# A change to a kernel

A Trainium2 kernel in raw Bass. Each change is traced through the code before it is run; then its result is given, and at the end why.

## The inputs

From the reference program:

~~~python
kernel_name = 'mk_flamingo_gated_d2_seqx_r4_c6ae40'
~~~

The reference program's inputs, by name, type and shape:

~~~text
x: float32 [16, 128, 512]
ctx_512: float32 [16, 128, 128]
g_xattn: float32 [2]
g_ffn: float32 [2]
L0_xattn_Wq: float32 [2048, 512]
L0_xattn_w_kc_q: float32 [16, 128, 384]
L0_xattn_w_kc_kv: float32 [16, 128, 128]
L0_xattn_W_qr: float32 [16, 384, 64]
L0_xattn_W_kr: float32 [16, 128, 64]
L0_xattn_Wo: float32 [512, 2048]
L0_ffn_Wr: float32 [512, 8]
L0_ffn_br: float32 [8]
L0_ffn_W1: float32 [512, 2048]
L0_ffn_b1: float32 [2048]
L0_ffn_W2: float32 [2048, 512]
L0_ffn_b2: float32 [512]
L0_ffn_A1: float32 [8, 16, 512]
L0_ffn_B1: float32 [8, 2048, 16]
L0_ffn_A2: float32 [8, 16, 2048]
L0_ffn_B2: float32 [8, 512, 16]
L1_xattn_Wq: float32 [512, 512]
L1_xattn_Wkv_expand: float32 [1024, 128]
L1_xattn_Wout: float32 [512, 512]
L1_ffn_U: float32 [8, 512, 64]
L1_ffn_V: float32 [8, 64, 512]
L1_ffn_W1: float32 [512, 512]
L1_ffn_b1: float32 [512]
L1_ffn_W2: float32 [512, 8]
L1_ffn_b2: float32 [8]
~~~

## The kernel

This version passes the check below. Parts that the changes do not touch are left out, as marked.

~~~python
from contextlib import ExitStack
import numpy as np
import concourse.bass as bass
from concourse import mybir
ALU = mybir.AluOpType
ACT = mybir.ActivationFunctionType
AX = mybir.AxisListType.X
F32 = mybir.dt.float32
FR = mybir.dt.float32r
BF16 = mybir.dt.bfloat16
U32 = mybir.dt.uint32
NT = 2048
D = 512
NM = 4
# ... lines 15 to 21 left out
class Queue:
    def __init__(self, sem):
        self.sem, self.ops, self.held = sem, [], []
    def wait(self, *ops):
        self.held += flat(ops)
    def do(self, fn, *waits):
        ws = self.held + flat(waits)
        self.held = []
        for w in ws:
            w.marked = True
        op = Op(self, fn, ws)
        self.ops.append(op)
        return op
# ... lines 35 to 54 left out
class DmaQueue(Queue):
# ... lines 56 to 58 left out
    def do(self, fn, *waits):
        n = len(self.ops)
        back = [self.ops[n - len(self.sems)]] if n >= len(self.sems) else []
        op = super().do(fn, *waits, back)
        op.sem, op.val = self.sems[n % len(self.sems)], 16 * (n // len(self.sems) + 1)
        return op
# ... lines 65 to 84 left out
class Buf:
    def __init__(self, ap):
        self.ap, self.free = ap, []
class Ring:
    def __init__(self, bufs):
        self.bufs, self.n = bufs, 0
    def take(self):
        b = self.bufs[self.n % len(self.bufs)]
        self.n += 1
        return b
def build(nc, i, out):
    ctx = ExitStack()
    with ctx:
        def sem(name):
            return ctx.enter_context(nc.semaphore(name))
        def sb(name, shape, dt, st=None):
            return (st or ctx).enter_context(nc.sbuf_tensor(name, shape, dt))
        PE, DVE, AC, PL = (Queue(sem(n)) for n in ("s_pe", "s_dve", "s_act", "s_pool"))
        SP = DmaQueue([sem(f"s_dma{k}") for k in range(NDS)])
        bank = [Buf(ctx.enter_context(nc.psum_tensor(f"bank{k}", [128, 512], F32))) for k in range(8)]
        AR = sb("AR", [128, 32768], FR)
        XT0 = sb("XT0", [128, 4096], FR)
        STG = sb("STG", [128, 3456], F32)
        XR = sb("XR", [128, 5, 512], F32)
        ident = sb("ident", [128, 128], F32)
        g4 = sb("g4", [128, 4], F32)
        tg = sb("tg", [128, 4], F32)
        mhalf = sb("mhalf", [128, 4], F32)
        st6 = sb("st6", [128, 4, 6], F32)
# ... lines 114 to 136 stand in the diff
        xr = Ring([Buf(XR[:, k, :]) for k in range(5)])
        slots = [Buf(STG[:, 512 * k:512 * k + 512]) for k in range(6)]
        def load(dst, src, *waits):
            return SP.do(lambda e: e.dma_start(dst, src), *waits)
        def mm(o, w, x, start, stop, *waits):
            return PE.do(lambda e: e.matmul(o, w, x, start=start, stop=stop, skip_group_check=True), *waits)
        def mm3(o, w, x, start, stop, *waits):
            mm(o, w[1], x[0], start, False, *waits)
            mm(o, w[0], x[1], False, False)
            return mm(o, w[0], x[0], False, stop)
        def tr(o, x, *waits):
            return PE.do(lambda e: e.transpose(o, x, ident[:, :]), *waits)
        def act(o, x, func, *waits, **kw):
            return AC.do(lambda e: e.activation(o, x, func, **kw), *waits)
        def tt(q, o, a, b, op, *waits):
            return q.do(lambda e: e.tensor_tensor(out=o, in0=a, in1=b, op=op), *waits)
        def ts(q, o, a, s1, s2, op0, op1, *waits):
            if op1 is None:
                return q.do(lambda e: e.tensor_scalar(out=o, in0=a, scalar1=s1, scalar2=None, op0=op0), *waits)
            return q.do(lambda e: e.tensor_scalar(out=o, in0=a, scalar1=s1, scalar2=s2, op0=op0, op1=op1), *waits)
        def stt(q, o, a, s, b, op0, op1, *waits):
            return q.do(lambda e: e.scalar_tensor_tensor(out=o, in0=a, scalar=s, in1=b, op0=op0, op1=op1), *waits)
        def copy(q, o, x, *waits):
            if q is AC:
                return act(o, x, ACT.Copy, *waits)
            return q.do(lambda e: e.tensor_copy(o, x), *waits)
        def red(o, x, op, *waits):
            return DVE.do(lambda e: e.tensor_reduce(out=o, in_=x, axis=AX, op=op), *waits)
        def recip(o, x, *waits):
            return DVE.do(lambda e: e.reciprocal(o, x), *waits)
        def split(hq, lq, hi, lo, x, *waits):
            h = copy(hq, hi, x, *waits)
            return tt(lq, lo, x, hi.bitcast(F32), ALU.subtract, h)
        def bc(ap, n):
            return ap.unsqueeze(2).to_broadcast([128, ap.shape[1], n])
        def wsplit(slot, src, n, hi, lo, *free, hq=None, rearr=None):
            raw = slot.ap[:, 0:n]
            ld = load(raw, src, slot.free)
            rv = rearr(raw) if rearr else raw
            op = split(hq or PL, PL, hi, lo, rv, ld, free)
            slot.free = [op]
            return op
# ... lines 179 to 181 left out
        o_tg = act(tg[:, :], g4[:, :], ACT.Tanh, ld_g)
        PE.wait(ld_id)
        XTs = {0: Buf(XT0)}
# ... lines 185 to 187 left out
        def ln_pre(ph, m, tb):
            par, t = (4 * ph + m) % 2, 4 * m + tb
            b = xr.take()
            ld = load(b.ap, xs[ph][128 * t:128 * t + 128, :], b.free, stored[ph][t])
            a1 = DVE.do(lambda e: e.bn_stats(st6[:, tb, :], b.ap), ld)
            a2 = DVE.do(lambda e: e.bn_aggr(mv[:, par, tb, :], st6[:, tb, :]), a1)
# ... lines 194 to 196 left out
        def ln_norm(ph, m, tb):
            par = (4 * ph + m) % 2
# ... lines 199 to 201 left out
        def ln_turn(ph, m, tb, xt, ring):
            b, a5 = lns.pop((ph, m, tb))
            k = ring.take()
            for c in range(4):
                o = tr(k.ap[:, 128 * c:128 * c + 128], b.ap[:, 128 * c:128 * c + 128], k.free if c == 0 else None, a5)
            b.free = [o]
            v = xt.ap[:, :].rearrange("p (h c t) -> p h c t", h=2, c=4)[:, :, :, 128 * tb:128 * tb + 128]
            kv_ = k.ap[:, :].rearrange("p (c t) -> p c t", c=4)
            lo = split(AC, DVE, v[:, 0], v[:, 1], kv_, o, xt.free)
            k.free = [lo]
            if tb == 3:
                xt.ready = lo
                xt.free = []
            return lo
        def xh(xt, c, sl=None):
            v = xt.ap[:, :].rearrange("p (h c t) -> p h c t", h=2, c=4)
            if sl is None:
                return v[:, 0, c, :], v[:, 1, c, :]
            return v[:, 0, c, sl], v[:, 1, c, sl]
        def last_ops():
            return [q.ops[-1] for q in (PE, DVE, AC, PL) if q.ops]
        def barrier():
            w = last_ops()
            for q in (DVE, AC, PL, SP):
# ... lines 226 to 247 stand in the diff
        ld_cs = load(cs[:, :, :], i["cs"])
        fr = {"kvc": [], "kvr": [], "tB": [], "KVT": [], "KVL": [], "Q": [], "K": [], "Pb": [[], []],
              "PT": [[], []], "CT": [[], []], "Msb": [], "sm": [[], []]}
        rd = {}
        def kv_rope(m):
            ld = load(kvc[:, :, :], i["ctx"][512 * m:512 * m + 512, :].rearrange("(b l) d -> l b d", b=4), fr["kvc"])
            cb = cs[:, 0, :].unsqueeze(1).to_broadcast([128, 4, 128])
            sl = cs[:, 1, 0:64].unsqueeze(1).to_broadcast([128, 4, 64])
            sr = cs[:, 1, 64:128].unsqueeze(1).to_broadcast([128, 4, 64])
            a = tt(PL, kvr[:, :, :], kvc[:, :, :], cb, ALU.mult, ld, ld_cs, fr["kvr"])
            b = tt(PL, tB[:, :, 0:64], kvc[:, :, 64:128], sl, ALU.mult, fr["tB"])
            c = tt(PL, tB[:, :, 64:128], kvc[:, :, 0:64], sr, ALU.mult)
            d = tt(PL, kvr[:, :, :], kvr[:, :, :], tB[:, :, :], ALU.add, a, b, c)
            fr["kvc"], fr["tB"] = [c], [d]
            return d
        def kv_turn(d):
            k = ring4.take()
# ... lines 265 to 284 left out
        sBA = Buf(STG[:, 1024:1280])
# ... lines 286 to 327 left out
        def p1_q(u):
            m, p = divmod(u, 8)
            xt = XTs[m % 2]
# ... lines 331 to 353 left out
        def p1_scores(u):
            ks, ns = [ring4.take(), ring4.take()], []
# ... lines 356 to 362 left out
            for j in range(2):
                S = sm[:, j, :]
                mx = red(S[:, 0:4], ks[j].ap[:, :].rearrange("p (b l) -> p b l", b=4), ALU.max, o, fr["sm"][j])
                nbs.append(ts(DVE, S[:, 0:4], S[:, 0:4], -1.0, None, ALU.mult, None, mx))
            for j in range(2):
                S, k = sm[:, j, :], ks[j]
# ... lines 369 to 392 left out
        def p1_pv(u, pts):
# ... lines 394 to 396 left out
            for half in range(2):
# ... lines 398 to 406 left out
                h_, l_ = CT[:, 512 * half:512 * half + 512], CT[:, 1024 + 512 * half:1536 + 512 * half]
                l = split(AC, DVE, h_, l_, k.ap[:, :], o, fr["CT"][half])
                k.free = [l]
                out_.append(l)
            if p == 7:
                fr["KVL"] = [o]
            return out_
        def p1_wo(u, cts, half):
            m, p = divmod(u, 8)
            for b in (2 * half, 2 * half + 1):
                for j in range(2):
                    n = 2 * b + j
                    s, s2 = slice(128 * n, 128 * n + 128), slice(1024 + 128 * n, 1152 + 128 * n)
                    o = mm3(bank[b].ap[:, :], (CT[:, s], CT[:, s2]), AREG[p]["G"][j], p == 0 and j == 0, p == 7 and j == 1,
                            (bank[b].free if p == 0 else None, cts[b // 2], AREG[p]["Gready"]) if j == 0 else None)
                if b % 2 == 1:
                    fr["CT"][b // 2] = [o]
                if p == 7:
# ... lines 425 to 465 stand in the diff
            a = act(rt[:, :, :], rt[:, :, :], ACT.Exp, a)
            a = red(S(1), rt[:, :, :], ALU.add, a)
            a = recip(S(1), S(1), a)
            a = tt(DVE, rt[:, :, :], rt[:, :, :], bc(S(1), 8), ALU.mult, a)
            bs = [DVE.do(lambda e, tb=tb: e.max(m8[:, tb, :], rt[:, tb, :]), a) for tb in range(4)]
# ... lines 471 to 529 stand in the diff
            ln_turn(0, 0, tb, XTs[0], ring4)
            if tb == 1:
                e = prep_a(0, lds)
        kv_turn(d0)
        kv_split(d0)
        wk = Buf(Pb[:, 0:1024])
        ldk = load(wk.ap, i["WkrT"])
        hi, lo = halves(WKR, 1024)
        rd["WKR"] = split(PL, PL, hi, lo, wk.ap, ldk)
        fr["Pb"] = [[rd["WKR"]], [rd["WKR"]]]
        prep_b(0, lds, e)
        NU = 32
        ns_, pts_, cts_ = {}, {}, {}
        kvd = {0: d0}
        p2ptr = [0]
        for u in range(NU + 3):
            m, p = divmod(u, 8)
            nl = None
            ph, nm = (0, m + 1) if m + 1 < NM else (1, 0)
# ... lines 549 to 553 left out
            if 1 <= u <= NU:
                ns_[u - 1] = p1_scores(u - 1)
            if u < NU:
                p1_q(u)
                p1_k(u)
            if u >= 3:
                p1_wo(u - 3, cts_.pop(u - 3), 1)
            if nl is not None:
                prep_b(u + 1, nl, ne)
            if 2 <= u <= NU + 1:
                cts_[u - 2] = p1_pv(u - 2, pts_.pop(u - 2))
                if (u - 2) % 8 == 7 and (u - 2) // 8 + 1 < NM:
                    kv_split(kvd[(u - 2) // 8 + 1])
            if u < NU and p == 7 and m + 1 < NM:
                kv_turn(kvd[m + 1])
            if u < NU and 3 <= p <= 6:
                ln_turn(ph, nm, p - 3, XTs[nm % 2], ring4)
            if u < NU and 2 <= p <= 5:
# ... lines 572 to 620 stand in the diff
            k = ringZ.take()
            zb[F] = k
            h1, l1 = FB[f][0], FB[f][1]
            for c in range(4):
                s = slice(128 * c, 128 * c + 128)
                o = mm3(k.ap[:, :], (h1[:, s], l1[:, s]), xh(xt, c), c == 0, False,
                        (k.free, xt.ready, fready[f]) if c == 0 else None)
            if f == 15:
                xt.free = [o]
# ... lines 630 to 641 stand in the diff
            k.free = [g2]
            H = AHf[F % 2]
            fr_ = ahfree[F % 2]
            s1 = split(DVE, DVE, H[0], H[1], a1b, g1, fr_)
            s2 = split(DVE, DVE, H[2], H[3], a2b, g2)
            t = tt(DVE, a2b, a2b, rbc, ALU.mult, s2, rd["rbc"])
            t = tt(DVE, a2b, a2b, a1b, ALU.add, t)
            f2["a1"] = [t, s1]
            s3 = split(DVE, DVE, H[4], H[5], a2b, t)
            f2["a2"] = [s3]
            if f == 15:
                f2["rbc"] = [t]
            return s2, s3
        def stCu(F, s2):
            f, H = F % 16, AHf[F % 2]
            A2 = (BA[:, F % 3, 2, :], BA[:, F % 3, 3, :])
            st, sp_ = f == 0, f == 15
            mm3(bank[4].ap[:, :], A2, (H[0], H[1]), st, sp_, s2, bank[4].free if st else None)
            o = mm3(bank[5].ap[:, :], A2, (H[2], H[3]), st, sp_, bank[5].free if st else None)
            bafree[F % 3] = [o]
            return o
        def stCm(F, s3, tbs):
            m, f = divmod(F, 16)
            H = AHf[F % 2]
            for b in tbs:
                s = slice(128 * b, 128 * b + 128)
                o = mm3(bank[b].ap[:, :], (H[4][:, s], H[5][:, s]), (FB[f][2], FB[f][3]), f == 0, False,
                        s3 if b == 0 else None, bank[b].free if f == 0 else None)
            if tbs[-1] == 3:
                ahfree[F % 2] = [o]
                if m == NM - 1:
                    flast[f] = o
        def stC(F, s2, s3):
            stCu(F, s2)
            stCm(F, s3, range(4))
# ... lines 677 to 688 stand in the diff
                sl = slice(128 * tb, 128 * tb + 128)
# ... lines 690 to 709 stand in the diff
                stored[2][t] = s_
        WV = (ar(0, 512), ar(512, 512))
        G3 = []
        for g in range(4):
            o = 1024 + 2304 * g
            G3.append(dict(Q=(ar(o, 512), ar(o + 512, 512)), K=(ar(o + 1024, 128), ar(o + 1152, 128)),
                           O=(ar(o + 1280, 512), ar(o + 1792, 512)), ready=[]))
        pieces = [("WV", i["WvT"], 512, WV, 0)]
        for g in range(4):
            last = (1024 + 2304 * (g + 1) - 1) // 2048
            pieces += [((g, "Q"), i["WqT"][g], 512, G3[g]["Q"], last), ((g, "K"), i["WkT"][g], 128, G3[g]["K"], last),
                       ((g, "O"), i["WoutT"][128 * g:128 * g + 128, :], 512, G3[g]["O"], last)]
        npc = [0]
        def p3_piece():
            key, src, n, dst, last = pieces.pop(0)
            op = wsplit(slots[npc[0] % 2], src, n, *dst, flast[last])
            npc[0] += 1
            if key == "WV":
                rd["WV"] = op
            elif key[1] == "O":
                G3[key[0]]["Oready"] = op
            else:
                G3[key[0]]["ready"].append(op)
        class Pick:
            def __init__(self, b):
# ... lines 735 to 754 stand in the diff
            if 11 <= f_ <= 14:
                ln_norm(*nxt, f_ - 11)
            if m == NM - 1 and f_ >= 6:
                for _ in range(2 if f_ % 2 else 1):
                    if pieces:
# ... lines 760 to 770 stand in the diff
                g1s[F + 1] = stA1(F + 1)
# ... lines 772 to 808 stand in the diff
        ld_cx = load(ctxb.ap.rearrange("p (b d) -> p b d", b=4), i["ctx"][0:512, :].rearrange("(b l) d -> l b d", b=4), ctxb.free)
        barrier()
        st3 = ExitStack()
        XTs[1] = Buf(AR[:, 22528:26624])
        XTs[1].free = last_ops()
        for s_ in slots[2:]:
            s_.free = last_ops()
        P3 = sb("P3", [128, 2, 2048], F32, st3)
        PT3 = sb("PT3", [128, 2048], F32, st3)
        Q3, K3 = MSK[:, 0, :], MSK[:, 1, :]
# ... lines 819 to 824 stand in the diff
        ld3 = [load(idb[:, :], i["identb"]), load(mkb[:, :], i["maskb"])]
        PE.wait(ld3)
        f3 = {"Q": [], "K": [], "V": [], "OT": [], "CXT": [], "cx": [], "P": [[[] for _ in range(4)] for _ in range(2)],
              "PT": [[], [], [], []], "sm": [[], [], [], []]}
        ring8 = Ring(bank)
        SC3 = float(1.0 / np.sqrt(np.float32(32)))
        def p3_ctx_load(m):
            b = xr.take()
            return b, load(b.ap.rearrange("p (b d) -> p b d", b=4),
                           i["ctx"][512 * m:512 * m + 512, :].rearrange("(b l) d -> l b d", b=4), b.free)
        def p3_ctx(m, xb, ld):
            k = ring8.take()
            for b in range(4):
                s = slice(128 * b, 128 * b + 128)
                o = tr(k.ap[:, s], xb.ap[:, s], (k.free, ld) if b == 0 else None)
            xb.free = [o]
            l = split(AC, DVE, CXT[:, 0, :], CXT[:, 1, :], k.ap[:, :], o, f3["CXT"])
            k.free = [l]
            rd["CXT"] = l
        def p3_v(m):
            es = []
# ... lines 846 to 853 left out
        def p3_q(u):
            m, g = divmod(u, 4)
            xt = XTs[m % 2]
# ... lines 857 to 876 left out
        def p3_scores(u):
            ks, ns = [ring8.take() for _ in range(4)], []
# ... lines 879 to 884 left out
            def largest(j):
                S, k = sm3[:, j, :], ks[j]
# ... lines 887 to 889 left out
            for j in range(4):
                k, nb = ks[j], nbs[j]
                S = sm3[:, j, :]
# ... lines 893 to 906 left out
        def p3_turn(u, ns):
            es = []
# ... lines 909 to 952 left out
        def w4_load():
            if w4:
                kind, c, hi, lo, src = w4.pop(0)
# ... lines 956 to 958 left out
        for u in range(18):
            m, g = divmod(u, 4)
            nxt = (2, m + 1, XTs[(m + 1) % 2]) if m + 1 < NM else (3, 0, XTs[0])
            tiles = ((0,), (1, 2), (3,))
            if u < 16 and g:
                for tb in tiles[g - 1]:
                    ln_norm(nxt[0], nxt[1], tb)
            if u >= 2:
                pts = p3_turn(u - 2, ns_.pop(u - 2))
            if 1 <= u <= 16:
                ns_[u - 1] = p3_scores(u - 1)
            if 0 < u < 16:
                p3_q(u)
                p3_k(u)
            if u < 16 and g:
                for tb in tiles[g - 1]:
                    ln_turn(nxt[0], nxt[1], tb, nxt[2], ring8)
            if u < 16 and g == 3 and m + 1 < NM:
                p3_ctx(m + 1, *cxl)
            if u >= 2:
# ... lines 979 to 984 stand in the diff
                for tb in tiles[g]:
                    ln_pre(nxt[0], nxt[1], tb)
            if u < 16 and g == 2 and m + 1 < NM:
                cxl = p3_ctx_load(m + 1)
            if u >= 2:
                w4_load()
        while w4:
            w4_load()
        st3.close()
        barrier()
        st4 = ExitStack()
# ... lines 996 to 999 left out
        x4ld, x4free = {}, [[] for _ in range(8)]
# ... lines 1001 to 1010 left out
        def p4_h(m):
            xt = XTs[m % 2]
            es = []
# ... lines 1014 to 1043 left out
        def ln4_pre(m, tb):
            par, t = m % 2, 4 * m + tb
            x = X4[:, 4 * (m % 2) + tb, :]
            a1 = DVE.do(lambda e: e.bn_stats(st6[:, tb, :], x), x4ld[t])
            a2 = DVE.do(lambda e: e.bn_aggr(mv[:, par, tb, :], st6[:, tb, :]), a1)
            a3 = ts(DVE, ve[:, par, tb:tb + 1], mv[:, par, tb, 1:2], EPS, None, ALU.add, None, a2)
            lns[3, m, tb] = tt(PL, rstd[:, par, tb:tb + 1], ve[:, par, tb:tb + 1], mhalf[:, 0:1], ALU.pow, a3)
        def ln4_norm(m, tb):
            par = m % 2
# ... lines 1053 to 1056 left out
        def p4_vx(m, tb, a):
            xt = XTs[m % 2]
# ... lines 1059 to 1093 left out
        for m in range(NM):
            es = p4_h(m)
# ... lines 1096 to 1102 left out
            vs, ls = {}, {}
# ... lines 1104 to 1124 left out
        def _(e):
            PE.emit(e)
        @block.vector
        def _(e):
            DVE.emit(e)
        @block.scalar
        def _(e):
            AC.emit(e)
        @block.gpsimd
        def _(e):
            PL.emit(e)
        @block.sync
        def _(e):
# ... lines 1138 to 1140 left out
def rope_tables():
    inv = (np.float32(1.0) / np.power(np.float32(10000.0), np.arange(0, 128, 2, dtype=np.float32) / np.float32(128)))
    fr = np.arange(128, dtype=np.float32)[:, None] * inv.astype(np.float32)[None, :]
# ... lines 1144 to 1146 left out
    return np.stack([cos, sin], axis=1)
def kernel(**inputs):
# ... lines 1149 to 1151 left out
    I = {k: np.asarray(v) for k, v in inputs.items()}
# ... lines 1153 to 1170 left out
    wa = np.concatenate([I["L0_ffn_A1"].transpose(2, 0, 1).reshape(D, 128), I["L0_ffn_Wr"]], axis=1)
    a["WA"] = C(wa.reshape(4, 128, 136).transpose(1, 0, 2).reshape(128, 544))
    a["br"] = rows(I["L0_ffn_br"])
    a["b1c"] = C(I["L0_ffn_b1"].reshape(16, 128).T)
    a["b2b"] = rows(I["L0_ffn_b2"])
    a["WqT"] = C(I["L1_xattn_Wq"].T.reshape(4, 128, 4, 128).transpose(2, 1, 0, 3).reshape(4, 128, 512))
    wkv = I["L1_xattn_Wkv_expand"].T
    a["WkT"] = C(wkv[:, :D].reshape(128, 4, 128).transpose(1, 0, 2))
    a["WvT"] = C(wkv[:, D:])
    a["WoutT"] = C(I["L1_xattn_Wout"].T)
    a["W1E"] = C(I["L1_ffn_W1"].reshape(4, 128, 4, 128).transpose(2, 1, 0, 3).reshape(4, 128, 512))
    a["VT"] = C(I["L1_ffn_V"].reshape(512, D).T.reshape(4, 128, 512))
    a["U"] = C(I["L1_ffn_U"].transpose(0, 2, 1).reshape(4, 128, D))
    a["W2E"] = C(I["L1_ffn_W2"].reshape(4, 128, 8).transpose(1, 0, 2))
    a["b14"] = C(I["L1_ffn_b1"].reshape(4, 128).T)
    a["b24"] = rows(I["L1_ffn_b2"])
    a["ident"] = np.eye(128, dtype=np.float32)
# ... lines 1188 to 1196 stand in the diff
    for name, v in a.items():
        arrays[f"in_{name}_dram"] = v
        aps[name] = nc.dram_tensor(f"in_{name}_dram", v.shape, mybir.dt.from_np(v.dtype), kind="ExternalInput").ap()
    out = nc.dram_tensor("out_0_dram", (NT, D), F32, kind="ExternalOutput").ap()
    build(nc, aps, out)
    r = run_bass_kernel_spmd(nc, [arrays], core_ids=[0])
    return r.results[0]["out_0_dram"].reshape(16, 128, D)
~~~

## The check

Each version is built for the chip and then run in the instruction-level simulator with its race detector on. The run must end, and the outputs must be finite and agree with the reference within bounds. A version can fail by a data race, a semaphore race, a deadlock, NaN or inf, wrong values, a read of memory that it has not written, or a refusal by the build. The simulator fills memory that was never written with NaN and refuses most reads of bytes that still belong to an earlier tile.

## Change 1, to the kernel above

~~~diff
--- before.py
+++ after.py
@@ -114,23 +114,37 @@
         mv = sb("mv", [128, 2, 4, 2], F32)
         ve = sb("ve", [128, 2, 4], F32)
         rstd = sb("rstd", [128, 2, 4], F32)
-        TM = sb("TM", [128, 4, 512], FR)
+        st12 = ExitStack()
         MSK = sb("MSK", [128, 2, 512], F32)
         rt = sb("rt", [128, 4, 8], F32)
         m8 = sb("m8", [128, 4, 8], F32)
         ix = sb("ix", [128, 4, 8], U32)
         ixf = rt
-        mA = sb("mA", [128, 4, 8], F32)
-        mB = sb("mB", [128, 4, 8], F32)
-        mR = sb("mR", [128, 4, 8], F32)
+        MM = sb("MM", [128, 4, 24], F32)
+        mA, mB, mR = MM[:, :, 0:8], MM[:, :, 8:16], MM[:, :, 16:24]
         brb = sb("brb", [128, 8], F32)
         io8 = sb("io8", [128, 8], F32)
         b1c = sb("b1c", [128, 16], F32)
-        sc = sb("sc", [128, 6, 4], F32)
+        sc = sb("sc", [128, 4, 4], F32)
         w1c = sb("w1c", [128, 2, 4], F32)
-        WAB = sb("WAB", [128, 2112], FR)
+        w12c = sb("w12c", [128, 2, 4], F32)
+        TM = sb("TM", [128, 4, 512], FR, st12)
+        WAB = sb("WAB", [128, 2112], FR, st12)
+        SEL = sb("SEL", [128, 4, 128], FR, st12)
+        with ExitStack() as st1:
+            PT = sb("PT", [128, 2048], FR, st1)
+            Pb = sb("Pb", [128, 1024], F32, st1)
+            CT = sb("CT", [128, 2048], FR, st1)
+            cs = sb("cs", [128, 2, 128], F32, st1)
+            Msb = sb("Msb", [128, 128], F32, st1)
+            sm = sb("sm", [128, 4, 8], F32, st1)
+            sb("gap", [128, 608], F32, st1)
+            Q = sb("Q", [128, 512], F32, st1)
+            K = sb("K", [128, 512], F32, st1)
+            kvr = sb("kvr", [128, 4, 128], F32, st1)
+        AH = sb("AH", [128, 6144], FR, st12)
+        BA = sb("BA", [128, 3, 4, 128], FR, st12)
         WAh, WAl, B2h, B2l = WAB[:, 0:544], WAB[:, 544:1088], WAB[:, 1088:1600], WAB[:, 1600:2112]
-        selm = STG[:, 3328:3456]
         scr = [nc.dram_tensor(f"scr{k}", [NT, D], F32, kind="Internal").ap() for k in range(3)]
         xs = [i["x"], scr[0], scr[1], scr[2], out]
         stored = [[None] * 16 for _ in range(5)]
@@ -226,22 +240,12 @@
                 q.wait([x for x in w if x.eng is not q])
         def ar(o, n):
             return AR[:, o:o + n]
-        st1 = ExitStack()
         XTs[1] = Buf(AR[:, 26624:30720])
         KVT = AR[:, 30720:31744]
         KVL = AR[:, 31744:32768]
         WKR = AR[:, 24576:26624]
-        PT = sb("PT", [128, 2048], FR, st1)
-        CT = sb("CT", [128, 2048], FR, st1)
-        Pb = sb("Pb", [128, 1024], F32, st1)
-        Q = sb("Q", [128, 512], F32, st1)
-        K = sb("K", [128, 512], F32, st1)
-        Msb = sb("Msb", [128, 128], F32, st1)
-        kvc = sb("kvc", [128, 4, 128], F32, st1)
-        kvr = sb("kvr", [128, 4, 128], F32, st1)
-        tB = sb("tB", [128, 4, 128], F32, st1)
-        cs = sb("cs", [128, 2, 128], F32, st1)
-        sm = sb("sm", [128, 4, 8], F32, st1)
+        kvc = MSK[:, 0, :].rearrange("p (b d) -> p b d", b=4)
+        tB = MSK[:, 1, :].rearrange("p (b d) -> p b d", b=4)
         ring4 = Ring(bank[4:8])
         for tb in range(4):
             ln_pre(0, 0, tb)
@@ -425,41 +429,64 @@
                     final(0, m, b, tg[:, 0:1], o, bank[b])
             if half:
                 AREG[p]["Glast"] = o
+        kept = {}
+        def final_load(ph, m, ring):
+            for t in range(4 * m, 4 * m + 4):
+                b = ring.take()
+                kept[ph, t] = b, load(b.ap, xs[ph][128 * t:128 * t + 128, :], b.free, stored[ph][t])
         def final(ph, m, tb, coef, o, acc):
             t = 4 * m + tb
-            b = xr.take()
-            ld = load(b.ap, xs[ph][128 * t:128 * t + 128, :], b.free, stored[ph][t])
+            b, ld = kept.pop((ph, t))
             f = stt(DVE, b.ap, acc.ap[:, :], coef, b.ap, ALU.mult, ALU.add, ld, o, o_tg)
             acc.free = [f]
             s = SP.do(lambda e: e.dma_start(xs[ph + 1][128 * t:128 * t + 128, :], b.ap), f)
             b.free = [s]
             stored[ph + 1][t] = s
         a1b, a2b, rbc, b2b = (STG[:, 1280 + 512 * k:1792 + 512 * k] for k in range(4))
-        f2 = {"TM": [], "rt": []}
+        f2 = {"TM": [], "rt": [], "sel": []}
         wab = []
         def router_load():
             used = [x.free for x in (sWq, sKq, sKc, sWo, sWr)]
             f2["a1"] = f2["a2"] = f2["rbc"] = used
-            slots[0].free = slots[1].free = sBA.free = used
-            f2["c"] = [load(selm, i["selm"], used), load(brb[:, :], i["br"]), load(io8[:, :], i["iota8"]),
+            slots[0].free = slots[1].free = used
+            raw = slots[2].ap
+            ld = load(raw[0:24, :], i["sel"], used)
+            f2["sel"] = copy(PL, SEL[0:24, :, :].rearrange("p a n -> p (a n)"), raw[0:24, :], ld)
+            f2["a1"] = sBA.free = [f2["sel"]]
+            for b in fslots:
+                b.free = [used, f2["sel"]]
+            f2["c"] = [load(brb[:, :], i["br"]), load(io8[:, :], i["iota8"]),
                        load(b1c[:, :], i["b1c"]), load(b2b, i["b2b"], used)]
             wab.append(wsplit(slots[0], i["WA"][:, 0:272], 272, WAh[:, 0:272], WAl[:, 0:272]))
             wab.append(wsplit(slots[1], i["WA"][:, 272:544], 272, WAh[:, 272:544], WAl[:, 272:544]))
             wab.append(wsplit(slots[0], i["B2T"], 512, B2h, B2l))
         def router_mm(ring):
-            xt, es = XTs[0], []
+            xt = XTs[0]
+            k = ring.take()
+            for c in range(4):
+                s = slice(136 * c + 128, 136 * c + 136)
+                o = mm3(k.ap[0:8, :], (WAh[:, s], WAl[:, s]), xh(xt, c), c == 0, c == 3,
+                        (k.free, wab, xt.ready) if c == 0 else None)
+            lg = copy(AC, rbc[0:8, :], k.ap[0:8, :], o, f2["rbc"])
+            k.free = [lg]
+            k = ring.take()
+            for c in range(4):
+                s = slice(136 * c, 136 * c + 128)
+                o = mm3(k.ap[:, :], (WAh[:, s], WAl[:, s]), xh(xt, c), c == 0, c == 3, k.free if c == 0 else None)
+            t1 = copy(AC, a1b, k.ap[:, :], o, f2["a1"])
+            k.free = [t1]
+            return lg, t1
+        def router_turn(lg, ring):
+            k = ring.take()
             for tb in range(4):
-                k = ring.take()
-                for c in range(4):
-                    o = mm3(k.ap[:, 0:136], xh(xt, c, slice(128 * tb, 128 * tb + 128)),
-                            (WAh[:, 136 * c:136 * c + 136], WAl[:, 136 * c:136 * c + 136]), c == 0, c == 3,
-                            (k.free, wab, xt.ready) if c == 0 else None)
-                a = tt(DVE, rt[:, tb, :], k.ap[:, 128:136], brb[:, :], ALU.add, o, f2["rt"], f2["c"])
-                b = copy(AC, a1b[:, 128 * tb:128 * tb + 128], k.ap[:, 0:128], a, f2["a1"])
-                k.free = [b]
-                es += [a, b]
-            return es
-        def router(es):
+                o = PE.do(lambda e, tb=tb: e.transpose(k.ap[:, 8 * tb:8 * tb + 8], rbc[0:8, 128 * tb:128 * tb + 128],
+                                                       ident[0:8, 0:8]), (k.free, lg) if tb == 0 else None)
+            f2["rbc"] = [o]
+            a = tt(DVE, rt[:, :, :], k.ap[:, 0:32].rearrange("p (t e) -> p t e", t=4),
+                   brb[:, :].unsqueeze(1).to_broadcast([128, 4, 8]), ALU.add, o, f2["rt"], f2["c"])
+            k.free = [a]
+            return a
+        def router(es, par):
             S = lambda k: sc[:, k, :]
             a = red(S(0), rt[:, :, :], ALU.max, es)
             a = tt(DVE, rt[:, :, :], rt[:, :, :], bc(S(0), 8), ALU.subtract, a)
@@ -471,59 +498,81 @@
             ms = [DVE.do(lambda e, tb=tb: e.max_index(ix[:, tb, :], m8[:, tb, :], rt[:, tb, :]), bs[tb]) for tb in range(4)]
             c = copy(DVE, ixf[:, :, :], ix[:, :, :], ms)
             r1 = recip(S(2), m8[:, :, 0])
-            q2 = tt(DVE, S(5), m8[:, :, 0], m8[:, :, 1], ALU.add)
+            q2 = tt(DVE, w12c[:, par, :], m8[:, :, 0], m8[:, :, 1], ALU.add)
             iob = io8[:, :].unsqueeze(1).to_broadcast([128, 4, 8])
-            e1 = tt(DVE, mA[:, :, :], iob, bc(ixf[:, :, 0], 8), ALU.is_equal, c)
-            e2 = tt(DVE, mB[:, :, :], iob, bc(ixf[:, :, 1], 8), ALU.is_equal)
+            e1 = tt(DVE, mA, iob, bc(ixf[:, :, 0], 8), ALU.is_equal, c)
+            e2 = tt(DVE, mB, iob, bc(ixf[:, :, 1], 8), ALU.is_equal)
             r = tt(DVE, S(3), S(2), m8[:, :, 1], ALU.mult, r1)
-            e1 = ts(DVE, mA[:, :, :], mA[:, :, :], 2.0, None, ALU.mult, None, e1)
-            e2 = ts(DVE, mB[:, :, :], mB[:, :, :], 2.0, None, ALU.mult, None, e2)
-            ts(DVE, S(5), S(5), tg[:, 1:2], None, ALU.mult, None, q2, o_tg)
-            ts(DVE, S(4), m8[:, :, 0], tg[:, 1:2], None, ALU.mult, None)
-            r = tt(DVE, mR[:, :, :], mB[:, :, :], bc(S(3), 8), ALU.mult, r, e2)
-            f = tt(DVE, mB[:, :, :], mB[:, :, :], mA[:, :, :], ALU.subtract, r, e1)
+            e1 = ts(DVE, mA, mA, 2.0, None, ALU.mult, None, e1)
+            e2 = ts(DVE, mB, mB, 2.0, None, ALU.mult, None, e2)
+            w2 = ts(DVE, w12c[:, par, :], w12c[:, par, :], tg[:, 1:2], None, ALU.mult, None, q2, o_tg)
+            w1 = ts(DVE, w1c[:, par, :], m8[:, :, 0], tg[:, 1:2], None, ALU.mult, None)
+            r = tt(DVE, mR, mB, bc(S(3), 8), ALU.mult, r, e2)
+            f = tt(DVE, mB, mB, mA, ALU.subtract, r, e1)
             f2["rt"] = [f]
+            rd["w", par] = [w1, w2]
             return f
-        def masks(f, ring):
-            EX = [a2b, rbc]
-            EXfree = [f2["a2"], f2["rbc"]]
-            ls = []
+        def mask_turn(f, ring):
+            k = ring.take()
             for tb in range(4):
-                x = EX[tb % 2].rearrange("p (k e r) -> p k e r", k=4, r=16)
-                T1 = a1b[:, 128 * tb:128 * tb + 128].rearrange("p (e r) -> p e r", r=16)
-                w = (f, EXfree[tb % 2])
-                tt(PL, x[:, 0], T1, bc(mA[:, tb, :], 16), ALU.mult, w)
-                c2 = tt(PL, x[:, 1], T1, bc(mB[:, tb, :], 16), ALU.mult)
-                copy(DVE, x[:, 2], bc(mA[:, tb, :], 16), w)
-                c4 = copy(DVE, x[:, 3], bc(mR[:, tb, :], 16))
-                k = ring.take()
-                for n in range(4):
-                    o = tr(k.ap[:, 128 * n:128 * n + 128], EX[tb % 2][:, 128 * n:128 * n + 128],
-                           (k.free, c2, c4) if n == 0 else None)
-                EXfree[tb % 2] = [o]
-                v = TM[:, :, 128 * tb:128 * tb + 128].rearrange("p (k h) t -> p k h t", k=2)
-                kv_ = k.ap[:, :].rearrange("p (k t) -> p k t", k=4)
-                l = split(AC, DVE, v[:, :, 0, :], v[:, :, 1, :], kv_[:, 0:2, :], o, f2["TM"])
-                l2 = copy(DVE, MSK[:, :, 128 * tb:128 * tb + 128], kv_[:, 2:4, :])
-                k.free = [l, l2]
-                ls += [l, l2]
-            f2["a1"] = [c2]
-            f2["a2"] = EXfree[0]
-            rd["TM"] = ls
+                o = tr(k.ap[0:24, 128 * tb:128 * tb + 128], MM[:, tb, :], (k.free, f) if tb == 0 else None)
+            f2["rt"] = f2["rt"] + [o]
+            l = split(AC, DVE, TM[0:24, 2, :], TM[0:24, 3, :], k.ap[0:24, :], o, f2["TM"])
+            k.free = [l]
+            return l
+        def masks(t1, l, ring):
+            mt = (TM[0:24, 2, :], TM[0:24, 3, :])
+            ks = [ring.take() for _ in range(3)]
+            oA = mm(ks[0].ap[:, :], SEL[0:24, 0, :], mt[0], True, True, ks[0].free, l, f2["sel"])
+            oB = mm(ks[1].ap[:, :], SEL[0:24, 1, :], mt[0], True, True, ks[1].free)
+            mm(ks[2].ap[:, :], SEL[0:24, 2, :], mt[1], True, False, ks[2].free)
+            oR = mm(ks[2].ap[:, :], SEL[0:24, 2, :], mt[0], False, True)
+            xA = tt(DVE, a2b, ks[0].ap[:, :], a1b, ALU.mult, oA, t1, f2["a2"])
+            cA = copy(AC, MSK[:, 0, :], ks[0].ap[:, :], xA, f2["MSK"])
+            ks[0].free = [xA, cA]
+            sA = split(AC, DVE, TM[:, 0, :], TM[:, 1, :], a2b, xA, f2["TM"])
+            xB = tt(DVE, a1b, ks[1].ap[:, :], a1b, ALU.mult, oB, xA)
+            ks[1].free = [xB]
+            cR = copy(AC, MSK[:, 1, :], ks[2].ap[:, :], oR)
+            ks[2].free = [cR]
             k = ring.take()
-            o = mm(k.ap[:, :], selm, MSK[:, 1, :], True, True, k.free, ls)
-            c = copy(AC, rbc, k.ap[:, :], o, EXfree[1])
-            k.free = [c]
-            rd["rbc"] = c
+            mm(k.ap[:, :], SEL[0:24, 3, :], mt[1], True, False, k.free)
+            oS = mm(k.ap[:, :], SEL[0:24, 3, :], mt[0], False, True)
+            cS = copy(AC, rbc, k.ap[:, :], oS, f2["rbc"])
+            k.free = [cS]
+            sB = split(AC, DVE, TM[:, 2, :], TM[:, 3, :], a1b, xB, oS)
+            f2["a1"], f2["a2"] = [sB], [sA]
+            rd["TA"], rd["TB"], rd["rbc"], rd["MSK"] = sA, sB, cS, [cA, cR]
         FB = [(ar(2048 * f, 512), ar(2048 * f + 512, 512), ar(2048 * f + 1024, 512), ar(2048 * f + 1536, 512))
               for f in range(16)]
         fready = [None] * 16
+        fslots = [slots[0], slots[1], Buf(a1b), Buf(a2b)]
+        fpend = []
         def fload(f, *free):
-            a = wsplit(slots[0], i["W1L"][f], 512, FB[f][0], FB[f][1], free, hq=AC)
-            b = wsplit(slots[1], i["W2"][128 * f:128 * f + 128, :], 512, FB[f][2], FB[f][3], free, hq=AC)
-            fready[f] = [a, b]
+            for k, src in enumerate((i["W1L"][f], i["W2"][128 * f:128 * f + 128, :])):
+                b = fslots.pop(0)
+                fslots.append(b)
+                fpend.append((f, k, b, load(b.ap, src, b.free), free))
+        def fsplit():
+            while fpend:
+                f, k, b, ld, free = fpend.pop(0)
+                op = split(AC, PL, FB[f][2 * k], FB[f][2 * k + 1], b.ap, ld, free)
+                b.free = [op]
+                fready[f] = [fready[f], op]
+        barady = {}
+        bafree = []
+        def ba_load(F):
+            f = F % 16
+            b = F % 3
+            raw = sBA.ap
+            ld1 = load(raw[:, 0:128], i["B1T"][:, 128 * f:128 * f + 128], sBA.free)
+            ld2 = load(raw[:, 128:256], i["A2T"][128 * f:128 * f + 128, :], sBA.free)
+            v = BA[:, b, :, :].rearrange("p (k h) n -> p k h n", k=2)
+            r2 = raw.rearrange("p (k n) -> p k n", k=2)
+            l = split(PL, PL, v[:, :, 0, :], v[:, :, 1, :], r2, ld1, ld2, bafree[b])
+            sBA.free = [l]
+            barady[F] = l
         lds = prep_load(0)
-        pend = None
         d0 = kv_rope(0)
         for tb in range(4):
             ln_norm(0, 0, tb)
@@ -572,49 +621,45 @@
                 ln_pre(ph, nm, p - 2)
             if u == 8:
                 router_load()
-            if u == 32:
-                es = router_mm(ring4)
-                fR = router(es)
-            if u == 33:
-                masks(fR, ring4)
             if u < NU and p == 6 and m + 1 < NM:
                 kvd[m + 1] = kv_rope(m + 1)
             if 1 <= u <= NU:
                 pts_[u - 1] = p1_turn(ns_.pop(u - 1))
             if 2 <= u <= NU + 1:
                 p1_wo(u - 2, cts_[u - 2], 0)
+            if u < NU and p == 7:
+                final_load(0, m, xr)
+            fsplit()
+            if u == 31:
+                f2["a1"] = f2["a1"] + fslots[0].free + fslots[1].free + fslots[2].free + fslots[3].free
+                f2["a2"] = f2["a1"]
+                fslots = slots[0:2]
+                lg, t1 = router_mm(ring4)
+            if u == 32:
+                fR = router(router_turn(lg, ring4), 0)
+            if u == 33:
+                lM = mask_turn(fR, ring4)
+                f2["MSK"] = [fr["kvc"], fr["tB"]]
+                bafree[:] = [fr["Q"], fr["K"], fr["kvr"]]
+                for F in range(2):
+                    ba_load(F)
             if u - 3 >= 24:
                 q = u - 3 - 24
                 w = [AREG[q]["Glast"], AREG[q]["Alast"]]
-                while p2ptr[0] < 16 and 2048 * (p2ptr[0] + 1) <= 3072 * (q + 1):
+                n = 0
+                while n < len(fslots) // 2 and 2048 * (p2ptr[0] + 1) <= 3072 * (q + 1):
                     fload(p2ptr[0], w)
                     p2ptr[0] += 1
-        kv_last = fr["KVL"]
-        st1.close()
-        barrier()
-        st2 = ExitStack()
-        AH = sb("AH", [128, 2, 3072], FR, st2)
-        BA = sb("BA", [128, 3, 4, 128], FR, st2)
+                    n += 1
+        masks(t1, lM, ring4)
+        p1_end = PE.ops[-1]
         ringZ = Ring([bank[6], bank[7]])
         AC.wait(f2["c"])
         DVE.wait(f2["c"])
         PE.wait(f2["c"])
         xt = XTs[0]
-        AHf = [[AH[:, k, 512 * j:512 * j + 512] for j in range(6)] for k in range(2)]
-        ahfree = [[], []]
-        bafree = [[], [], []]
-        barady = {}
-        def ba_load(F):
-            f = F % 16
-            b = F % 3
-            raw = sBA.ap
-            ld1 = load(raw[:, 0:128], i["B1T"][:, 128 * f:128 * f + 128], sBA.free)
-            ld2 = load(raw[:, 128:256], i["A2T"][128 * f:128 * f + 128, :], sBA.free)
-            v = BA[:, b, :, :].rearrange("p (k h) n -> p k h n", k=2)
-            r2 = raw.rearrange("p (k n) -> p k n", k=2)
-            l = split(PL, PL, v[:, :, 0, :], v[:, :, 1, :], r2, ld1, ld2, bafree[b])
-            sBA.free = [l]
-            barady[F] = l
+        AHf = [[AH[:, 3072 * k + 512 * j:3072 * k + 512 * j + 512] for j in range(6)] for k in range(2)]
+        ahfree = [[fr["PT"], fr["Pb"]], [fr["CT"], fr["Msb"], fr["sm"]]]
         zb = {}
         def stA0(F):
             f = F % 16
@@ -630,12 +675,12 @@
         def stA1(F):
             f, k = F % 16, zb[F]
             o = mm3(k.ap[:, :], (BA[:, F % 3, 0, :], BA[:, F % 3, 1, :]), (TM[:, 0, :], TM[:, 1, :]), False, True,
-                    barady[F], rd["TM"])
+                    barady[F], rd["TA"])
             return act(a1b, k.ap[:, :], ACT.Gelu_apprx_tanh, o, f2["a1"], bias=b1c[:, f:f + 1], scale=1.0)
         def stB(F, g1):
             m, f = divmod(F, 16)
             k = zb[F]
-            o = mm3(k.ap[:, :], (BA[:, F % 3, 0, :], BA[:, F % 3, 1, :]), (TM[:, 2, :], TM[:, 3, :]), False, True, g1)
+            o = mm3(k.ap[:, :], (BA[:, F % 3, 0, :], BA[:, F % 3, 1, :]), (TM[:, 2, :], TM[:, 3, :]), False, True, g1, rd["TB"])
             if f == 15:
                 f2["TM"] = [o]
             g2 = act(a2b, k.ap[:, :], ACT.Gelu_apprx_tanh, o, f2["a2"], bias=b1c[:, f:f + 1], scale=1.0)
@@ -677,12 +722,14 @@
         flast = [None] * 16
         def tail():
             pm = PE.ops[-1]
-            a = tt(DVE, MSK[:, 0, :], MSK[:, 0, :], bank[4].ap[:, :], ALU.mult, pm, rd["rbc"])
+            a = tt(DVE, MSK[:, 0, :], MSK[:, 0, :], bank[4].ap[:, :], ALU.mult, pm, rd["MSK"])
             bank[4].free = [a]
             b = tt(DVE, MSK[:, 1, :], MSK[:, 1, :], bank[5].ap[:, :], ALU.mult)
             bank[5].free = [b]
             t = tt(DVE, MSK[:, 0, :], MSK[:, 0, :], MSK[:, 1, :], ALU.add, a, b)
-            return split(AC, DVE, AHf[1][0], AHf[1][1], MSK[:, 0, :], t, ahfree[1])
+            s = split(AC, DVE, AHf[1][0], AHf[1][1], MSK[:, 0, :], t, ahfree[1])
+            f2["MSK"] = [s]
+            return s
         def tail_mm(s):
             os_ = []
             for tb in range(4):
@@ -690,20 +737,19 @@
                 os_.append(mm3(bank[tb].ap[:, :], (AHf[1][0][:, sl], AHf[1][1][:, sl]), (B2h, B2l), False, True, s, wab))
             ahfree[1] = [os_[-1]]
             return os_
-        def tail_x(m):
+        def tail_load(m):
             bs = []
             for tb in range(4):
                 t = 4 * m + tb
                 b = xr.take()
-                ld = load(b.ap, xs[1][128 * t:128 * t + 128, :], b.free, stored[1][t])
-                bs.append((b, stt(DVE, b.ap, b2b, sc[:, 5, tb:tb + 1], b.ap, ALU.mult, ALU.add, ld, f2["c"])))
-            w1s = copy(DVE, w1c[:, m % 2, :], sc[:, 4, :])
-            return bs, w1s
-        def tail_out(m, os_, bs, w1s):
+                bs.append((b, load(b.ap, xs[1][128 * t:128 * t + 128, :], b.free, stored[1][t])))
+            return bs
+        def tail_out(m, os_, bs):
             for tb in range(4):
                 t = 4 * m + tb
-                b, e = bs[tb]
-                f = stt(DVE, b.ap, bank[tb].ap[:, :], w1c[:, m % 2, tb:tb + 1], b.ap, ALU.mult, ALU.add, e, os_[tb], w1s)
+                b, ld = bs[tb]
+                e = stt(DVE, b.ap, b2b, w12c[:, m % 2, tb:tb + 1], b.ap, ALU.mult, ALU.add, ld, rd["w", m % 2], f2["c"])
+                f = stt(DVE, b.ap, bank[tb].ap[:, :], w1c[:, m % 2, tb:tb + 1], b.ap, ALU.mult, ALU.add, e, os_[tb])
                 bank[tb].free = [f]
                 s_ = SP.do(lambda e, t=t, b=b: e.dma_start(xs[2][128 * t:128 * t + 128, :], b.ap), f)
                 b.free = [s_]
@@ -735,20 +781,20 @@
                 self.b = b
             def take(self):
                 return self.b
+        def ba_next(F):
+            if F + 2 < NF:
+                ba_load(F + 2)
+        tails = []
         NF = 64
-        ba_load(0)
-        ahfree[0] = []
         stA0(0)
         g1s = {0: stA1(0)}
         ss = {}
         for F in range(NF):
             m, f_ = divmod(F, 16)
-            if F < 16:
-                while p2ptr[0] < 16 and p2ptr[0] <= f_ + 3:
-                    fload(p2ptr[0])
-                    p2ptr[0] += 1
-            if F + 1 < NF:
-                ba_load(F + 1)
+            fsplit()
+            if p2ptr[0] < 16:
+                fload(p2ptr[0], p1_end)
+                p2ptr[0] += 1
             nxt = (1, m + 1) if m + 1 < NM else (2, 0)
             if 10 <= f_ <= 13:
                 ln_pre(*nxt, f_ - 10)
@@ -760,11 +806,14 @@
                         p3_piece()
             if f_ < 14:
                 ss[F] = stB(F, g1s.pop(F))
+                if tails:
+                    tail_out(*tails.pop())
                 if F + 1 not in zb:
                     stA0(F + 1)
                 g1s[F + 1] = stA1(F + 1)
                 if f_ > 0:
                     stC(F - 1, *ss.pop(F - 1))
+                ba_next(F)
             elif f_ == 14:
                 ss[F] = stB(F, g1s.pop(F))
                 stA0(F + 1)
@@ -772,37 +821,40 @@
                 ln_turn(*nxt, 0, xt, Pick(zb[F]))
                 s2, s3 = ss.pop(F - 1)
                 stCu(F - 1, s2)
-                stCm(F - 1, s3, range(0, 2))
+                ba_next(F)
                 ln_turn(*nxt, 1, xt, Pick(zb[F]))
-                stCm(F - 1, s3, range(2, 4))
+                stCm(F - 1, s3, range(4))
+                ln_turn(*nxt, 2, xt, Pick(zb[F]))
             else:
                 s2, s3 = ss.pop(F - 1)
                 ss[F] = stB(F, g1s.pop(F))
-                ln_turn(*nxt, 2, xt, Pick(zb[F - 1]))
                 stCu(F - 1, s2)
-                stCm(F - 1, s3, range(0, 2))
+                ba_next(F)
                 ln_turn(*nxt, 3, xt, Pick(zb[F - 1]))
-                stCm(F - 1, s3, range(2, 4))
-                bs, w1s = tail_x(m)
+                stCm(F - 1, s3, range(4))
+                bs = tail_load(m)
                 if m + 1 < NM:
-                    es = router_mm(ringZ)
+                    r7 = Ring([zb[F - 1], zb[F]])
+                    lg, t1 = router_mm(r7)
+                    fR = router(router_turn(lg, r7), (m + 1) % 2)
                 stC(F, *ss.pop(F))
                 s = tail()
                 if m + 1 < NM:
-                    fR = router(es)
                     stA0(F + 1)
-                    stA0(F + 2)
+                    lM = mask_turn(fR, r7)
                 os_ = tail_mm(s)
                 if m + 1 < NM:
-                    masks(fR, Ring([bank[4], bank[5]]))
-                tail_out(m, os_, bs, w1s)
+                    masks(t1, lM, Ring([bank[4], bank[5], zb[F]]))
+                tails.append((m, os_, bs))
                 if m + 1 < NM:
+                    stA0(F + 2)
                     g1s[F + 1] = stA1(F + 1)
-        st2.close()
+        st12.close()
         P4o = 10240
         V4 = (ar(P4o, 2048), ar(P4o + 2048, 2048))
         U4 = (ar(P4o + 4096, 2048), ar(P4o + 6144, 2048))
         E4 = (ar(P4o + 8192, 2048), ar(P4o + 10240, 2048))
+        tail_out(*tails.pop())
         while pieces:
             p3_piece()
         ctxb = xr.take()
@@ -819,6 +871,8 @@
         V3 = sb("V3", [128, 4, 512], F32, st3)
         OT = AR[:, 28672:32768].rearrange("p (h g n) -> p h g n", h=2, g=4)
         CXT = AR[:, 26624:27648].rearrange("p (h n) -> p h n", h=2)
+        XF = sb("XF", [128, 4, 512], F32, st3)
+        xf = Ring([Buf(XF[:, k, :]) for k in range(4)])
         idb = sb("idb", [128, 128], BF16, st3)
         mkb = sb("mkb", [128, 128], BF16, st3)
         sm3 = sb("sm3", [128, 4, 8], F32, st3)
@@ -979,6 +1033,8 @@
                 p3_av(u - 2, pts)
             if u > 4 and g == 1 and m < NM:
                 p3_v(m)
+            if u < 16 and g == 3:
+                final_load(2, m, xf)
             if u >= 2 and g == 1:
                 p3_wo(m - 1)
             if u < 16 and g < 3:
@@ -1188,9 +1244,12 @@
     a["identb"] = np.eye(128).astype(ml_dtypes.bfloat16)
     a["maskb"] = np.triu(np.full((128, 128), -1e30), 1).astype(ml_dtypes.bfloat16)
     a["cs"] = rope_tables()
-    sel = np.zeros((128, 128), np.float32)
-    sel[::16, :] = 0.5
-    a["selm"] = sel
+    sel = np.zeros((24, 4, 128), np.float32)
+    for e in range(8):
+        for k in range(3):
+            sel[8 * k + e, k, 16 * e:16 * e + 16] = 1
+        sel[16 + e, 3, :] = 0.5
+    a["sel"] = sel.reshape(24, 512)
     a["iota8"] = rows(np.arange(8, dtype=np.float32))
     nc = bacc.Bacc("TRN2", target_bir_lowering=False, num_devices=1, dynamic_dma_scratch_size=1024)
     arrays, aps = {}, {}
~~~

### Trace

1. Diff, hunk by hunk.
 - Allocation: TM, WAB, SEL, AH and BA go into `st12`. Phase 1 tiles are opened and closed in `st1` first, so AH and BA share their bytes. MM replaces mA/mB/mR, `sc` shrinks to 4 rows, w12c is new, and kvc/tB become views of MSK.
 - `final_load` prefetches into xr (later xf), and `final` pops from `kept`.
 - Router: logits and T1 are computed transposed. `router_turn`, `mask_turn` and a SEL-based `masks` are new.
 - `fload`/`fsplit` run over four staging buffers; `ba_load` moves up.
 - The barrier and `st1.close()`/`st2` between phases 1 and 2 go; `ahfree`/`bafree` start from phase 1 frees.
 - The tail splits into `tail_load` and a deferred `tail_out`; the f_ 14/15 order and ring use change.
 - Phase 3 gets XF; the host supplies `sel` [24,512].

2. Space, in bytes per partition. AR 131072 + XT0 16384 + STG 13824 + XR 10240 + ident 512 + g4/tg/mhalf 48 + st6 384 + mv/ve/rstd 128 = 172592. MSK 4096, rt/m8/ix 384, MM 384 and the small constants 256 give 177712. `st12` holds 8192+8448+2048+24576+6144 = 49408, total 227120. The SBUF page of the Trainium skill gives 224 KiB active, 229376; less the 1024 asked by `dynamic_dma_scratch_size=1024` leaves 228352. About 1.2 KiB remains, and small-tile padding is tens of bytes. The old phase 1 sum was 226736, so growth is 384. In phase 3, P3, PT3, V3, XF, idb, mkb and sm3 take 41600, which is less than `st12` did.

3. Overlay. In words: PT 0, Pb 2048, CT 3072, cs 5120, Msb 5376, sm 5504, gap 5536 to 6144, exactly AH's 6144. Q, K and kvr of 512 words each are exactly BA's three slots. `ahfree` half 0 names PT and Pb; half 1 names CT, Msb and sm. Is cs uncovered? Its printed reads are PL's in `kv_rope`, last at u=22. Result `d` feeds `kv_turn`, then PE scores and DVE's `red`, long before DVE writes AHf[1][4] at F=1. That chain orders it. `bafree[:]` is read at u=33; Q and K were last used by `p1_scores(31)` at u=32, and kvr by the m=3 turn/split at u=23 and 25. The lines setting those frees are left out, but the old code's reuse rested on the same lists.

4. kvc and tB in MSK. `cA` on AC waits `f2["MSK"] = [fr["kvc"], fr["tB"]]`, that is c and d of the last rope. `cR` follows in the AC queue, whose strict FIFO the PSUM page states, and the wait preceding cA has already been met. Later `f2["MSK"] = [s]` follows the tail's reads.

5. Staging. slots[0:2] are STG 0:1024, sBA 1024:1280, a1b 1280:1792, a2b 1792:2304, rbc to 2816, b2b to 3328. `sel` lands in 1024:1536; sBA, a1b and the fslots wait for its copy. Trips: u=27 loads f0; u=28 f1 and f2; u=29 f3; u=30 f4 and f5; each next u calls `fsplit()` before reusing a buffer. At u=31 all frees join `f2["a1"]`, then `fslots = slots[0:2]`. f6 to f9 follow through u=34; f10 to f15 at F=0 to 5 under `p1_end`. Does any stage want a weight early? f10 is split at F=1 and needed at F=9; f9 is split at F=0. The region bound `2048 * (p2ptr[0] + 1) <= 3072 * (q + 1)` still keeps each f inside finished regions. WKR, XTs[1], KVT and KVL are replaced only after `p1_end`, the last phase 1 PE instruction.

6. Router. `xt.ready` for (1,0) comes from `ln_turn` at u=30, before `router_mm` at u=31. Logits occupy k.ap[0:8], are copied to rbc[0:8], and are transposed with `ident[0:8, 0:8]` into 8 columns each: shapes [8,128] to [128,8]. MM[:, tb] goes [128,24] to [24,128]. The SEL products contract 24 rows to 128. All operands start at partition 0, PE writes only PSUM, and DVE's `xA` has one PSUM input.

7. Values. Rows 0:8 are mA (0 or 2) and 8:16 are mB minus mA (0 or ±2), so using `mt[0]` alone loses nothing. mR uses both halves. Weight 0.5 over rows 16:24 gives the ratio that selm gave. TM[:, 0:2] gets T1·mA and TM[:, 2:4] T1·mB, as before; T1 is already in (e r) by t layout.

8. TM reuse: does `sB` destroy the [0:24] masks early? It waits oS, the last mask read, on in-order PE. `cA` waits `xA`, so AC and DVE do not share bank ks[0] at one time; the fourth take waits `[xA, cA]` where three banks make it ks[0] again.

9. Banks at F=15. `ln_turn` 3 uses zb[14] (bank 6). r7 gives bank 6 (logits), 7 (T1), 6 (`router_turn`). `stA0(16)` takes bank 6 after `k.free = [a]`. The fourth r7 take, `mask_turn`, is bank 7, not the live bank 6. `masks` uses 4, 5, 7, 4; banks 4 and 5 wait the tail's frees. `stA0(17)` takes bank 7 after `cR`. At F=16 17 is already in zb, so no duplicate.

10. BA: `ba_next(F)` loads F+2 into slot (F-1)%3 and is recorded after `stCu(F-1)` set its free, including at f_ 14 and 15. At F=16 slot 0 was freed by `stCu(15)`. The first trip's slot 2 waits kvr.

11. xr, five buffers. Initial LN takes 0–3; u=2..5 take 4,0,1,2; u=7 takes 3,4,0,1, all turned by u=6. u=10 takes 2, turned at u=5; u=11 takes 3, freed by `final` at u=9. Phase 2 `tail_load` follows the last LN turn, and `tail_out` at F=16 precedes LN at F=26. xf is loaded at u=3, 7, 11, 15 and `p3_wo` runs at u=5, 9, 13, 17; that `p3_wo` calls `final(2, ...)` is in a left-out line.

12. Coefficients: w1c and w12c use parity (m+1)%2 while the pending `tail_out` reads m%2. Its first op waits `rd["w", m % 2]`. sc keeps only rows 0 to 3, all the printed uses. The f2["a1"], f2["a2"] and f2["rbc"] waits cover router writes after `stB(15)`.

13. Deadlock: every added wait names an already recorded op and each queue keeps record order, so no cycle forms. DMA semaphore reuse still carries the `back` wait.

14. Weighing: no fault found. The riskiest access is DVE and PL writing AH and BA over phase 1 tiles without the barrier; `ahfree = [[fr["PT"], fr["Pb"]], [fr["CT"], fr["Msb"], fr["sm"]]]` and `bafree[:]` close it, with cs by the chain in step 3. The residual risk is space and the unseen lines. A pass is forecast.

Verdict before the run: it passes the check (chance of passing: 81 in 100).

### Result

The version passed the check.

## Why change 1 passed

A near version failed with a data race:

~~~text
PsumBankConflict: PSUM bank conflict (core 0): Activation READ(bank4) and the earlier DVE READ(bank4) both use PSUM bank 4, partitions 0-31, and nothing orders them: the earlier instruction is DVE instruction #532 and engine Activation is only synchronized with DVE instructions through #529.
Prior Instruction I-9245 : DVE TensorTensor wait:S[s_pool]>=128 out=[dt.float32@STG_set+1792:[[3456, 128], [1, 512]]] in=[dt.float32@bank4_set:[[512, 128], [1, 512]], dt.float32@STG_set+1280:[[3456, 128], [1, 512]]] op=AluOpType.mult  update:S[s_dve]++1
[cut]
~~~

From that version to this one:

~~~diff
--- before.py
+++ after.py
@@ -529,5 +529,5 @@
             oR = mm(ks[2].ap[:, :], SEL[0:24, 2, :], mt[0], False, True)
             xA = tt(DVE, a2b, ks[0].ap[:, :], a1b, ALU.mult, oA, t1, f2["a2"])
-            cA = copy(AC, MSK[:, 0, :], ks[0].ap[:, :], oA, f2["MSK"])
+            cA = copy(AC, MSK[:, 0, :], ks[0].ap[:, :], xA, f2["MSK"])
             ks[0].free = [xA, cA]
             sA = split(AC, DVE, TM[:, 0, :], TM[:, 1, :], a2b, xA, f2["TM"])
~~~

The riskiest point is the new `masks`. Two engines read the bank of `ks[0]`: DVE in `xA = tt(DVE, a2b, ks[0].ap[:, :], a1b, ...)` and ScalarE in `cA`.

The line that keeps it right is `cA = copy(AC, MSK[:, 0, :], ks[0].ap[:, :], xA, f2["MSK"])`. Waiting on `xA`, and so on its producer `oA`, makes the ScalarE read start after the DVE read has completed. `ks[0].free = [xA, cA]` then holds the next matmul into that bank.

The near version waited on `oA` only. Its message names the earlier DVE `TensorTensor` reading `bank4`, writing `STG_set+1792` (`a2b`) with `STG_set+1280` (`a1b`) as input: that is `xA`. The record of the unordered Activation read of bank 4 is cut, but `cA` is a ScalarE read of that bank in `masks`, and its line is the only one that differs in the version that passed.

The rule comes from the message and from the Trainium skill's PSUM page: ScalarE and VectorE reads of one bank and quadrant at once collide, reads against reads included. `ks[1]` and `ks[2]` each have one reader.

The removed phase barrier is covered by `ahfree` and `bafree`, which name the phase 1 frees, and by `p1_end` for the weights loaded in phase 2; `cs` is covered through the dependency chain.

On a chip. No chip run of this version is shown, and a pass in the simulator leaves that open.

The trace in hindsight. The forecast was right. Step 8 decided it: "`cA` waits `xA`, so AC and DVE do not share bank ks[0] at one time" is exactly the near version's missing order. Step 14 nevertheless named the AH/BA overlay as the riskiest access.

Step 2 is false: "st6 384" is 4·6·4 = 96 bytes. The total is therefore 226832, not "227120"; about 1,300 bytes remain; the old sum is 226448, not "226736". The growth of 384 stands.

Step 11 is false: "u=10 takes 2, turned at u=5". Buffer 2 was loaded at u=5 and turned at u=6; the conclusion holds.

Steps 3 and 11 rest partly on left-out lines that set frees or call `final`. The pass settles the space doubt for the build.

To carry over. When rewritten PSUM evacuation gives one bank two readers on ScalarE and VectorE, check that one read waits on the other and not merely on the matmul that produced the data.
